# A change to a kernel

A Trainium2 kernel in raw Bass. Each change is traced through the code before it is run; then its result is given, and at the end why.

## The inputs

From the reference program:

~~~python
kernel_name = 'mk_macaron_d1_jaxref_r8_279c5a'
~~~

The reference program's inputs, by name, type and shape:

~~~text
L0_attn_x: float32 [4, 512, 128]
L0_attn_sink_bias: float32 []
L0_attn_Wq: float32 [128, 128]
L0_attn_bq: float32 [128]
L0_attn_Wk: float32 [32, 128]
L0_attn_bk: float32 [32]
L0_attn_Wv: float32 [32, 128]
L0_attn_bv: float32 [32]
L0_attn_Wo: float32 [128, 128]
L0_attn_bo: float32 [128]
L0_ffn_gate_w: float32 [8, 128]
L0_ffn_W1: float32 [8, 128, 512]
L0_ffn_b1: float32 [8, 512]
L0_ffn_W2: float32 [8, 512, 128]
L0_ffn_b2: float32 [8, 128]
L0_ffn_sW1: float32 [128, 512]
L0_ffn_sb1: float32 [512]
L0_ffn_sW2: float32 [512, 128]
L0_ffn_sb2: float32 [128]
~~~

## The kernel

This version passes the check below. Parts that the changes do not touch are left out, as marked.

~~~python
from collections import namedtuple
from contextlib import ExitStack
import concourse.bass as bass
from concourse import mybir
ALU = mybir.AluOpType
ACT = mybir.ActivationFunctionType
AX = mybir.AxisListType
F32 = mybir.dt.float32
F16 = mybir.dt.float16
BF16 = mybir.dt.bfloat16
I32 = mybir.dt.int32
P = 128
WS = 64.0
# ... lines 14 to 16 left out
HT = 8
RT = 23
def units_of(part, ph, *which):
    if part == "S":
# ... lines 21 to 27 left out
for part, *which in ORDER:
    added = [] if part == "none" else units_of(part, *which)
    UNITS += added
    STEP += range(NSTEP, NSTEP + len(added))
    NSTEP += which[0] if part == "none" else len(added)
# ... lines 33 to 43 left out
PE_AT = {
# ... lines 45 to 49 left out
    ('xtr', 1, 3): 34.52, ('xtr', 1, 4): 35.51, ('xtr', 1, 5): 36.51, ('att_tr', 0): 38.01, ('qk', 0): 39.01,
    ('att_tr', 1): 40.01, ('v', 0): 40.02, ('xtr', 1, 6): 40.51, ('qk', 1): 42.01, ('scores', 0, 0): 42.02,
    ('scores', 0, 1): 42.51, ('v', 1): 43.01, ('xtr', 1, 7): 44.51, ('scores', 1, 0): 45.01, ('scores', 1, 1): 45.02,
# ... lines 53 to 57 left out
    ('qk', 2): 64.51, ('xtr', 2, 3): 64.52, ('v', 2): 64.53, ('att_tr', 3): 66.51, ('xtr', 2, 4): 66.52,
    ('xtr', 2, 5): 67.01, ('scores', 2, 0): 67.51, ('qk', 3): 68.01, ('scores', 2, 1): 69.01, ('v', 3): 69.02,
    ('xtr', 2, 6): 69.03, ('scores', 3, 0): 72.01, ('scores', 3, 1): 72.02, ('pt', 2, 0): 73.01, ('pv', 2, 0): 74.01,
# ... lines 61 to 66 left out
    ('xtr', 3, 10): 110.51, ('xtr', 3, 11): 110.52,}
ACT_AT = {
    ('hi_w', 0): 0.8, ('hi_w', 1): 0.81, ('hi_w', 2): 1.8, ('hi_w', 3): 1.81, ('hi_w', 4): 2.8, ('hi_w', 5): 2.81,
    ('tanh', 0): 3.01, ('hi_w', 6): 3.8, ('hi_w', 7): 3.81, ('xevict', 0, 0): 7.02, ('xevict', 0, 1): 8.01,
    ('xevict', 0, 2): 9.02, ('w_hi',): 12.6, ('xevict', 0, 3): 13.51, ('xevict', 0, 4): 13.52,
    ('xevict', 0, 5): 13.53, ('tanh', 1): 14.6, ('xevict', 0, 6): 18.01, ('xevict', 0, 7): 20.01,
# ... lines 73 to 85 stand in the diff
    ('xevict', 3, 0): 92.01, ('xevict', 3, 1): 93.01, ('xevict', 3, 2): 96.51, ('xevict', 3, 3): 96.52,
    ('xevict', 3, 4): 96.53, ('xevict', 3, 5): 101.01, ('xevict', 3, 6): 102.01, ('xevict', 3, 7): 104.51,
    ('xevict', 3, 8): 105.51, ('xevict', 3, 9): 107.01, ('xevict', 3, 10): 110.51, ('xevict', 3, 11): 110.52,}
DVE_AT = {
    ('gap', 0): 0, ('w1_lo', 0): 0.1, ('place', 0): 0.2, ('tiles', 0): 0.3, ('w1_lo', 1): 0.35, ('final', 0): 0.4,
    ('w1_lo', 2): 0.54, ('w1_lo', 3): 0.56, ('w1_lo', 4): 0.58, ('w1_lo', 5): 0.6, ('w1_lo', 6): 0.62,
    ('w1_lo', 7): 0.64, ('lo', 2): 1, ('lo', 3): 1.05, ('wo',): 6, ('gates', 0): 7, ('evict', 1, 0): 9.6,
# ... lines 93 to 108 stand in the diff
    ('shift', 7): 80.17, ('lo', 7): 81.52, ('evict', 3, 2): 82.09, ('evict', 3, 3): 82.095, ('pick', 3): 83.13,
    ('gap', 3): 84.44, ('place', 3): 85.15, ('gates', 3): 89.37, ('tiles', 3): 89.45, ('final', 3): 90.14,
    ('comb', 2, 0): 91.67, ('comb', 2, 1): 95.54, ('comb', 3, 0): 131, ('comb', 3, 1): 131.2,}
POOL_AT = {
    ('att_pow', 0): 36.67, ('att_pow', 1): 37.85, ('xres', 0): 38.81, ('xres', 1): 39.26, ('pow', 4): 47.71,
    ('pow', 5): 50.45, ('att_pow', 2): 61.96, ('xres', 2): 63.65, ('xres', 3): 64.48, ('att_pow', 3): 64.75,
# ... lines 115 to 120 left out
MB = 4
# ... lines 122 to 125 left out
def ring_uses():
    first = [("gate",)] + [("tr", 0, q) for q in range(4)] + [("logits", 0)]
    use, k = {}, 0
    for stage in first + in_order(PE_AT):
        use[stage] = k
        k += 2 if stage[0] in ("qk", "scores", "pt") else 1
    return use
USE = ring_uses()
def macaron_kernel(nc, x_in, sink_in, wq_in, bq_in, wk_in, bk_in, wv_in, bv_in, wo_in, bo_in,
                   gate_in, w1_in, b1_in, w2_in, b2_in, sw1_in, sb1_in, sw2_in, sb2_in, out):
    NBLK, BT, D = x_in.shape
    E, _, F = w1_in.shape
    NE = E + 1
    SHARED = E
    TT = BT // P
# ... lines 141 to 144 left out
    KVD = wk_in.shape[0]
    HD = 16
    G = KVD // HD
    HG = D // HD // G
    WIN = 32
    STRIPS = BT // WIN
    HS = STRIPS // 2
    KW = 2 * WIN
    VC = HD + 2
    NS = G * HS
    assert D == P and NT == 2 * HT and RT == 2 * HTOK // P + E - 1 and TT == 4 and FC == 4
    with ExitStack() as ctx:
        def sb(name, shape, dt=F32):
            return ctx.enter_context(nc.sbuf_tensor(name, shape, dt))
        def sem(name):
            return ctx.enter_context(nc.semaphore(name))
        xr = [nc.dram_tensor(f"xr{ph}", (HTOK, 2 * D), F16).ap() for ph in range(4)]
        yd = [nc.dram_tensor(f"yd{ph}", (2 * HTOK + SLOTS, D), F32).ap() for ph in range(4)]
        bd = nc.dram_tensor("bd", (2, NE, D), F16).ap()
        z = ctx.enter_context(nc.psum_tensor("z", [P, 2, BT], F32))
        y = ctx.enter_context(nc.psum_tensor("y", [P, 2, BT], F32))
        m = ctx.enter_context(nc.psum_tensor("m", [P, MB, BT], F32))
        x = sb("x", [P, NT, D])
# ... lines 168 to 175 stand in the diff
        w1_tile = sb("w1_tile", [P, WR, WW + FC])
        sw1 = sb("sw1", [P, 2 * FC, P], F16)
        w2 = sb("w2", [P, NE, FC, D])
        wb2 = sb("wb2", [2, NE, D], F16)
        b_raw, b_hi, b_lo = sb("b_raw", [NE, D]), sb("b_hi", [NE, D], F16), sb("b_lo", [NE, D], F16)
        b1_raw = sb("b1_raw", [E * FC, P])
        sb1_raw, sb1 = sb("sb1_raw", [FC, P]), sb("sb1", [P, FC])
        xs = [sb(f"xs{h}", [P, HT, 2 * D], F16) for h in range(2)]
        xt = [sb(f"xt{h}", [P, 2, HT * P], F16) for h in range(2)]
        XR, XT, HB, YR = 8, 3, 4, 8
        PAIRS = (RT + 1) // 2
        xg = sb("xg", [P, XR, 2 * D], F16)
        xgt = sb("xgt", [P, XT, 2, 2, P], F16)
        h32 = sb("h32", [P, HB, BT])
        ysb = sb("ysb", [P, YR, D])
        ident, ident16, identb = sb("ident", [P, P]), sb("ident16", [P, P], F16), sb("identb", [P, P], BF16)
        upper16, ones16 = sb("upper16", [P, P], F16), sb("ones16", [P, P], F16)
        coli, col, col16 = sb("coli", [P, P], I32), sb("col", [P, P]), sb("col16", [P, P], F16)
        rowi, row_q, row_h = sb("rowi", [P, 3], I32), sb("row_q", [P, 1]), sb("row_h", [P, 1])
        gate_raw = sb("gate_raw", [E, D])
        gate_hi, gate_lo = sb("gate_hi", [P, E], F16), sb("gate_lo", [P, E], F16)
        lg = sb("lg", [P, HT, E])
        pair, before = sb("pair", [P, HT, E, E]), sb("before", [P, E, E])
        rank, chosen = sb("rank", [P, HT, E]), sb("chosen", [P, 2, HT, E])
        sel16 = sb("sel16", [P, HT, E], F16)
# ... lines 201 to 206 left out
        at_lane = sb("at_lane", [P, 2 * HT, P], F16)
        at_tile = sb("at_tile", [P, 2 * HT, RT])
        told = sb("told", [P, 2 * HT, 3, RT], F16)
# ... lines 210 to 212 left out
        te = sb("te", [P, 4, RT], I32)
        from_row, to_row = sb("from_row", [P, 4, RT], I32), sb("to_row", [P, 4, RT], I32)
        lsel, lpair = sb("lsel", [P, 2, HT, E]), sb("lpair", [P, 2, HT])
        gap, th, s_gate = sb("gap", [P, HT]), sb("th", [P, HT]), sb("s_gate", [P, 4, 2, HT])
        wq_raw, wk_raw, wo_raw = sb("wq_raw", [P, D]), sb("wk_raw", [P, D]), sb("wo_raw", [P, D])
# ... lines 218 to 232 stand in the diff
        mx, mxs = sb("mx", [P, NS]), sb("mxs", [P, NS])
        pt = sb("pt", [P, 2, G, HS // 2, P])
        den, rden = sb("den", [P, HS // 2, G, 2]), sb("rden", [P, HS // 2, G, 2])
        o32 = sb("o32", [P, HS, G, HD])
        ot = sb("ot", [P, 2, BT])
# ... lines 238 to 242 left out
        xn = sb("xn", [P, NR, TT, D])
        x_loaded = [sem(f"x_loaded{b}") for b in range(NBLK)]
        w1_loaded = [sem(f"w1_loaded{e}") for e in range(NE)]
        w2_loaded = [sem(f"w2_loaded{e}") for e in range(NE)]
        gate_loaded, b_loaded, aw_loaded = sem("gate_loaded"), sem("b_loaded"), sem("aw_loaded")
        made, dve_made, rows_made = sem("made"), sem("dve_made"), sem("rows_made")
        b_hi_done, b_split, b_stored, b_ready, b1_ready = sem("b_hi_done"), sem("b_split"), sem("b_stored"), sem("b_ready"), sem("b1_ready")
        gate_hi_done, gate_ready = sem("gate_hi_done"), sem("gate_ready")
        w_hi_done, w_split, w1_hi_done, w1_split = sem("w_hi_done"), sem("w_split"), sem("w1_hi_done"), sem("w1_split")
        wo_ready, aw_hi_done, aw_ready, masks_made = sem("wo_ready"), sem("aw_hi_done"), sem("aw_ready"), sem("masks_made")
        m_ready, m_done = sem("m_ready"), [sem(f"m_done{k}") for k in range(MB)]
        z_ready, gelu_done, unit_done = sem("z_ready"), sem("gelu_done"), sem("unit_done")
        y_used = [sem("y_used0"), sem("y_used1")]
        w1_copied = [sem(f"w1_copied{k}") for k in range(WR)]
        n_stats, n_aggr, n_var, n_rstd, n_nmr, n_xn = (
            sem(n) for n in ("n_stats", "n_aggr", "n_var", "n_rstd", "n_nmr", "n_xn"))
        pre_hi_done, pre_lo_done = sem("pre_hi_done"), sem("pre_lo_done")
        rows_stored = [sem(f"rows_stored{ph}") for ph in range(4)]
        router = [sem(f"router{ph}") for ph in range(4)]
        sel_ready, told_ready, rows_known, te_ready, th_ready = (
            sem(n) for n in ("sel_ready", "told_ready", "rows_known", "te_ready", "th_ready"))
        gap_ready, s_ready = sem("gap_ready"), sem("s_ready")
        gathered = [sem(f"gathered{k}") for k in range(XR)]
# ... lines 266 to 272 stand in the diff
        xres_done, stored = sem("xres_done"), sem("stored")
        def bank(k):
            return m[:, k % MB, :]
        def bank16(k):
            return m[:, k % MB, 0:BT // 2].bitcast(F16)
        def w1_part(e, part):
            return w1[:, e, 0:WW].bitcast(F16)[:, part * FC * P:(part + 1) * FC * P].rearrange("p (c f) -> p c f", f=P)
        def moved(eng, k):
            eng.wait_ge(m_done[k % MB], k // MB + 1)
        def bank_free(pe, k):
            if k >= MB:
                moved(pe, k - MB)
# ... lines 285 to 292 left out
        NORMS = [("pre", b) for b in range(NBLK)] + [("pre" if s[0] == "stats" else "att", s[1]) for s in in_order(
            {s: at for s, at in DVE_AT.items() if s[0] in ("stats", "att_stats")})]
        def strided(ap, offset, dims):
            return bass.AP(ap.tensor, offset, dims)
        AW_LOADS = 2 * G + 7
        block = ctx.enter_context(nc.Block())
        @block.sync
        def _(sp):
# ... lines 301 to 304 left out
            def load_w2(e):
                src = sw2_in if e == SHARED else w2_in[e]
                sp.dma_start(w2[:, e], src.rearrange("(c p) h -> p c h", p=P)).then_inc(w2_loaded[e], 16)
# ... lines 308 to 315 left out
            def load_attention():
                sp.dma_start(wq_raw[:, :], wq_in).then_inc(aw_loaded, 16)
                for g in range(G):
                    r = g * HG * HD
                    sp.dma_start(wk_raw[r:r + HG * HD, :], strided(wk_in, g * HD * D, [[0, HG], [D, HD], [1, D]]))\
                        .then_inc(aw_loaded, 16)
                    sp.dma_start(bk[r:r + HG * HD, :], strided(bk_in, g * HD, [[0, HG], [1, HD], [1, 1]]))\
                        .then_inc(aw_loaded, 16)
                sp.dma_start(wv_raw[:, :], wv_in).then_inc(aw_loaded, 16)
                sp.dma_start(wo_raw[:, :], wo_in).then_inc(aw_loaded, 16)
                sp.dma_start(bq[:, :], bq_in.rearrange("(p a) -> p a", a=1)).then_inc(aw_loaded, 16)
                sp.dma_start(bv[:, :], strided(bv_in, 0, [[0, P], [1, KVD]])).then_inc(aw_loaded, 16)
                sp.dma_start(bo[:, :], strided(bo_in, 0, [[0, P], [1, D]])).then_inc(aw_loaded, 16)
                sp.dma_start(sink[:, :], strided(sink_in, 0, [[0, P], [1, 1]])).then_inc(aw_loaded, 16)
# ... lines 330 to 394 left out
        def _(pool):
# ... lines 396 to 399 left out
            def gather(r):
# ... lines 401 to 404 left out
                if r >= XR:
                    old = UNITS[ROUTED[r - XR]]
                    pool.wait_ge(m_ready, USE[("xtr", old.ph, old.i // 2)] + 1)
# ... lines 408 to 416 left out
            def residual(b):
                pool.wait_ge(combined, b + 1)
                pool.tensor_tensor(xres[:, b % 2], x[:, tiles_of(b)],
                                   bo[:, :].unsqueeze(1).broadcast_to([P, TT, D]), ALU.add).then_inc(xres_done, 1)
# ... lines 421 to 470 left out
        def _(pe):
            experts = {}
            def first_routed(u):
# ... lines 474 to 483 left out
                for c in range(FC):
                    part = to[:, c * P:(c + 1) * P]
# ... lines 486 to 510 left out
            def second_routed(u):
# ... lines 512 to 515 left out
                for c in range(FC):
                    pe.matmul(to, h32[:, u % HB, c * P:(c + 1) * P],
                              w2[:, bass.ds(e, 1), c, :].rearrange("p a d -> p (a d)"), start=(c == 0), stop=False,
                              skip_group_check=True)
                pe.matmul(to, ones16[0:2, :], wb2[:, bass.ds(e, 1), :].rearrange("p a d -> p (a d)"), start=False, stop=True,
                          skip_group_check=True).then_inc(unit_done, 1)
            def second_shared(u):
# ... lines 523 to 532 left out
                if c == FC - 1:
                    if u == FC - 1:
                        pe.wait_ge(b_ready, 16)
                    op = pe.matmul(to.rearrange("p (t d) -> p t d", d=D), ones16[0:2, :],
                                   wb2[:, SHARED, :].unsqueeze(1).broadcast_to([2, TT, D]), start=False, stop=True,
                                   skip_group_check=True)
# ... lines 539 to 547 left out
            def three(to, a_hi, a_lo, b_hi, b_lo, start=True, stop=True):
                pe.matmul(to, a_hi, b_hi, start=start, stop=False, skip_group_check=True)
                pe.matmul(to, a_hi, b_lo, start=False, stop=False, skip_group_check=True)
                return pe.matmul(to, a_lo, b_hi, start=False, stop=stop, skip_group_check=True)
            def turn_tokens(ph, q):
# ... lines 553 to 560 left out
                op.then_inc(m_ready, 1)
            def turn_rows(ph, q):
# ... lines 563 to 571 left out
                op.then_inc(m_ready, 1)
            def logits(ph):
# ... lines 574 to 579 left out
                for t in range(HT):
                    cols = slice(t * P, (t + 1) * P)
                    op = three(bank(k)[:, t * E:(t + 1) * E], xt[ph % 2][:, 0, cols], xt[ph % 2][:, 1, cols],
                               gate_hi[:, :], gate_lo[:, :], start=(t == 0))
                op.then_inc(m_ready, 1)
            def positions(ph):
# ... lines 586 to 588 left out
                pe.matmul(bank(k)[:, 0:HT * E], upper16[:, :], sel16[:, :, :].rearrange("p t e -> p (t e)"), start=True,
                          stop=False, skip_group_check=True)
                for t in range(HT):
                    op = pe.matmul(bank(k)[:, (t + 1) * E:(HT + 1) * E].rearrange("p (t e) -> p t e", e=E),
                                   ones16[:, :], sel16[:, t, :].unsqueeze(1).broadcast_to([P, HT - t, E]),
                                   start=False, stop=(t == HT - 1), skip_group_check=True)
                op.then_inc(m_ready, 1)
            def tell_slots(ph):
# ... lines 597 to 599 left out
                for n in range(2 * HT):
                    op = pe.matmul(bank(k)[:, 0:3 * RT], at_lane[:, n, :], told[:, n, :, :].rearrange("p a j -> p (a j)"),
                                   start=(n == 0), stop=(n == 2 * HT - 1), skip_group_check=True)
                op.then_inc(m_ready, 1)
            def turn_weights():
                k = USE[("turn_w",)]
                bank_free(pe, k)
                pe.wait_ge(aw_loaded, 16 * AW_LOADS)
# ... lines 608 to 611 left out
                pe.transpose(bank(k)[:, AW:AW + P], wo_perm[:, :], ident[:, :]).then_inc(m_ready, 1)
            def turn_attended(b):
# ... lines 614 to 619 left out
                op.then_inc(m_ready, 1)
            def queries_keys(b):
                k = USE[("qk", b)]
                bank_free(pe, k)
                bank_free(pe, k + 1)
                moved(pe, USE[("att_tr", b)])
                if b == 0:
                    pe.wait_ge(aw_ready, 1)
                xh, xl = xa_hi[:, b % 2, WIN:], xa_lo[:, b % 2, WIN:]
                three(bank(k), aw_hi[:, 0:P], aw_lo[:, 0:P], xh, xl).then_inc(m_ready, 1)
                three(bank(k + 1), aw_hi[:, P:2 * P], aw_lo[:, P:2 * P], xh, xl).then_inc(m_ready, 1)
            def values(b):
                k = USE[("v", b)]
                bank_free(pe, k)
                moved(pe, USE[("att_tr", b)])
                if b == 0:
                    pe.wait_ge(aw_ready, 1)
                for j in range(HS):
                    for par in range(2):
                        at = slice(j * KW + par * WIN, j * KW + par * WIN + KW)
                        op = three(m[par * KW:(par + 1) * KW, k % MB, j * KVD:(j + 1) * KVD],
                                   xa_hi[:, b % 2, at], xa_lo[:, b % 2, at],
                                   aw_hi[:, 2 * P:AW], aw_lo[:, 2 * P:AW], start=(j == 0))
                op.then_inc(m_ready, 1)
            def scores(b, hf):
                k = USE[("scores", b, hf)]
# ... lines 646 to 651 stand in the diff
                for i in range(HS):
# ... lines 653 to 663 stand in the diff
                for g in range(G):
                    k = USE[("pt", b, hf)] + g
                    bank_free(pe, k)
                    for j in range(HS // 2):
                        at = g * HS * KW + j * 2 * KW
                        op = pe.transpose(bank(k)[:, j * P:(j + 1) * P], probs[:, b % 2, hf, at:at + 2 * KW], ident[:, :])
                    op.then_inc(m_ready, 1)
            def outputs(b, hf):
# ... lines 672 to 674 left out
                for g in range(G):
                    moved(pe, USE[("pt", b, hf)] + g)
                    for j in range(HS // 2):
                        at = (j * G + g) * 2 * VC
                        jj = hf * (HS // 2) + j
                        op = pe.matmul(bank(k)[:, at:at + 2 * VC], pt[:, hf, g, j, :],
                                       v32[:, b % 2, jj, g, :, :].rearrange("p a c -> p (a c)"),
                                       start=(j == 0 and g == 0), stop=True, skip_group_check=True)
                op.then_inc(m_ready, 1)
            def project(b):
# ... lines 685 to 687 left out
                for t in range(TT):
                    cols = slice(t * P, (t + 1) * P)
                    op = pe.matmul(bank(k)[:, cols], ot[:, b % 2, cols], wo[:, :], start=(t == 0), stop=True,
                                   skip_group_check=True)
                op.then_inc(m_ready, 1)
            def extras(n, second):
                for stage in in_order(PE_AT):
                    if int(2 * PE_AT[stage] // 1) != 2 * n + second:
                        continue
                    name, arg = stage[0], stage[1:]
# ... lines 698 to 711 left out
                    if name == "qk":
# ... lines 713 to 715 left out
                    if name == "scores":
                        scores(*arg)
# ... lines 718 to 728 left out
            pe.transpose(bank(0)[:, E + FC:E + FC + E * FC], b1_raw[:, :], ident[0:E * FC, 0:E * FC]).then_inc(m_ready, 1)
# ... lines 730 to 740 left out
        def _(act):
            def gelu(u):
# ... lines 743 to 745 left out
                if UNITS[u].routed:
                    r = ROUTED.index(u)
                    act.wait_ge(w1_copied[r % WR], 16 * (r // WR + 1))
                    bias = w1_tile[:, r % WR, WW:]
                    for c in range(FC):
                        cols = slice(c * P, (c + 1) * P)
                        op = act.activation(h32[:, u % HB, cols], z[:, u % 2, cols], ACT.Gelu, bias=bias[:, c:c + 1],
                                            scale=1 / WS)
                    op.then_inc(gelu_done, 1)
                else:
                    c = UNITS[u].c
                    act.activation(h32[:, u % HB, :], z[:, u % 2, :], ACT.Gelu, bias=sb1[:, c:c + 1], scale=1 / WS)\
                        .then_inc(gelu_done, 1)
            def rows_out(u):
# ... lines 760 to 763 left out
                act.activation(ysb[:, r % YR, :], y[:, Y_USE[u] % 2, 0:D], ACT.Copy).then_inc(y_used[Y_USE[u] % 2], 1)
            def split_shared_hi():
                act.wait_ge(w1_loaded[SHARED], 16)
                act.activation(sw1[:, 0:FC, :], w1_raw[:, SHARED].rearrange("p (c f) -> p c f", f=P), ACT.Copy, scale=WS)\
                    .then_inc(w_hi_done, 1)
            def split_hi(e):
                act.wait_ge(w1_loaded[e], 16)
                act.activation(w1_part(e, 0), w1_raw[:, e].rearrange("p (c f) -> p c f", f=P), ACT.Copy, scale=WS)\
                    .then_inc(w1_hi_done, 1)
            def normalized(kind, b):
# ... lines 774 to 777 left out
                if n >= NR:
                    old, ob = NORMS[n - NR]
                    if old == "att":
                        act.wait_ge(m_ready, USE[("att_tr", ob)] + 1)
                    else:
                        act.wait_ge(pre_lo_done, ob + 1)
                for t in range(TT):
                    op = act.activation(xn[:, s, t, :], x[:, T + t, :], ACT.Identity, bias=nmr[:, s, t:t + 1],
                                        scale=rstd[:, s, t:t + 1])
                op.then_inc(n_xn, 1)
            def pre_hi(g):
# ... lines 789 to 793 left out
                act.activation(xs[ph % 2][:, TT * j:TT * (j + 1), 0:D], xn[:, n % NR], ACT.Copy).then_inc(pre_hi_done, 1)
            def evict_rows(ph, q):
                k = USE[("xtr", ph, q)]
                n = min(2, RT - 2 * q)
                act.wait_ge(m_ready, k + 1)
                if ph > 0 or q >= XT:
                    old_ph, old_q = divmod(ph * PAIRS + q - XT, PAIRS)
                    act.wait_ge(z_ready, routed_at(old_ph, min(2 * old_q + 1, RT - 1)) + 1)
                act.activation(xgt[:, (ph * PAIRS + q) % XT, 0:n].rearrange("p t k d -> p (t k d)"), bank16(k)[:, 0:2 * n * P], ACT.Copy)\
                    .then_inc(m_done[k % MB], 1)
            def attended_hi(b):
# ... lines 805 to 830 stand in the diff
                act.activation(at, at, ACT.Exp).then_inc(exp_done, 1)
            def probs_turned(b, hf):
                k = USE[("pt", b, hf)]
                for g in range(G):
                    act.wait_ge(m_ready, k + g + 1)
                    if b >= 1:
                        act.wait_ge(m_ready, USE[("pv", b - 1, hf)] + 1)
                    act.activation(pt[:, hf, g].rearrange("p j k -> p (j k)"), bank(k + g), ACT.Copy)\
                        .then_inc(m_done[(k + g) % MB], 1)
            def tanh(ph):
                act.wait_ge(gap_ready, ph + 1)
                if ph > 0:
                    act.wait_ge(s_ready, ph)
                act.activation(th[:, :], gap[:, :], ACT.Tanh, scale=0.5).then_inc(th_ready, 1)
            def turned_weights_hi():
                k = USE[("turn_w",)]
# ... lines 847 to 853 stand in the diff
                        continue
                    name, arg = stage[0], stage[1:]
                    if name == "xevict":
                        evict_rows(*arg)
                    if name == "xn":
                        normalized("pre", *arg)
                        pre_hi(*arg)
                    if name == "att_xn":
# ... lines 862 to 871 stand in the diff
                        probs_turned(*arg)
                    if name == "tanh":
                        tanh(*arg)
                    if name == "w_hi":
                        turned_weights_hi()
# ... lines 877 to 885 left out
            act.wait_ge(m_ready, 1)
            act.activation(sb1[:, :], bank(0)[:, E:E + FC], ACT.Copy)
            act.activation(w1[:, :, WW:], bank(0)[:, E + FC:E + FC + E * FC].rearrange("p (e c) -> p e c", c=FC),
                           ACT.Copy).then_inc(b1_ready, 1)
            act.activation(gate_hi[:, :], bank(0)[:, 0:E], ACT.Copy, scale=WS).then_inc(gate_hi_done, 1)
            act.wait_ge(b_loaded, 2 * 16)
            act.activation(b_hi[:, :], b_raw[:, :], ACT.Copy).then_inc(b_hi_done, 1)
# ... lines 893 to 907 left out
        def _(dve):
# ... lines 909 to 917 left out
            def statistics(kind, b):
# ... lines 919 to 933 left out
                dve.tensor_scalar(ve[:, s], mv[:, s, :, 1], EPS, None, ALU.add).then_inc(n_var, 1)
# ... lines 935 to 946 left out
            def evict_tokens(ph, q):
                k = USE[("tr", ph, q)]
                dve.wait_ge(m_ready, k + 1)
# ... lines 950 to 952 left out
                op.then_inc(m_done[k % MB], 1)
            def add_shared(u):
# ... lines 955 to 959 left out
                dve.scalar_tensor_tensor(x[:, tiles_of(b), :], y[:, use % 2, :].rearrange("p (t d) -> p t d", d=D), 0.5,
                                         x[:, tiles_of(b), :], ALU.mult, ALU.add).then_inc(y_used[use % 2], 1)
                x_last[b] = (y_used[use % 2], use // 2 + 1)
            def pick_experts(ph):
                k = USE[("logits", ph)]
                dve.wait_ge(m_ready, k + 1)
                if ph == 0:
                    dve.wait_ge(made, 5)
                dve.tensor_scalar(lg[:, :, :], bank(k)[:, 0:HT * E].rearrange("p (t e) -> p t e", e=E), 1 / WS, None,
                                  ALU.mult).then_inc(m_done[k % MB], 1)
# ... lines 970 to 975 left out
                if ph > 0:
                    dve.wait_ge(m_ready, USE[("pos", ph - 1)] + 1)
                dve.tensor_scalar(sel16[:, :, :], rank[:, :, :], 1.5, None, ALU.is_lt).then_inc(sel_ready, 1)
            def chosen_gap(ph):
# ... lines 980 to 987 left out
                dve.tensor_tensor(gap[:, :], lpair[:, 0], lpair[:, 1], ALU.subtract).then_inc(gap_ready, 1)
            def place_pairs(ph):
                k = USE[("pos", ph)]
                dve.wait_ge(m_ready, k + 1)
# ... lines 992 to 998 left out
                dve.tensor_tensor(posb[:, :, :], pos, base[:, :].unsqueeze(1).broadcast_to([P, HT, E]), ALU.add)\
                    .then_inc(m_done[k % MB], 1)
                moved(dve, k)
                chained(dve.tensor_tensor(slotm[:, :, :, :], chosen[:, :, :, :],
                                          posb[:, :, :].unsqueeze(1).broadcast_to([P, 2, HT, E]), ALU.mult), ph)
                chained(dve.tensor_reduce(slot32[:, :], slotm[:, :, :, :].rearrange("p k t e -> p (k t) e"), AX.X, ALU.add),
# ... lines 1005 to 1008 left out
                chained(dve.tensor_tensor(start[:, :], slot32[:, :], lane[:, :], ALU.subtract), ph)
                if ph > 0:
                    dve.wait_ge(m_ready, USE[("idx", ph - 1)] + 1)
# ... lines 1012 to 1015 left out
                for a in range(2):
                    dve.tensor_tensor(told[:, :, a, :], at_tile[:, :, :],
                                      id32[:, a, :].unsqueeze(2).broadcast_to([P, 2 * HT, RT]), ALU.mult)
                dve.tensor_copy(told[:, :, 2, :], at_tile[:, :, :]).then_inc(told_ready, 1)
            def tile_experts(ph):
                chained(dve.scalar_tensor_tensor(ends[:, :], tiles[:, :], 128.0, base[:, :], ALU.mult, ALU.add), ph)
                chained(dve.tensor_tensor(passed[:, :, :], c128[:, :].unsqueeze(2).broadcast_to([P, RT, E]),
                                          ends[:, :].unsqueeze(1).broadcast_to([P, RT, E]), ALU.is_ge), ph)
                chained(dve.tensor_reduce(count[:, :], passed[:, :, :], AX.X, ALU.add), ph)
                dve.tensor_scalar(te[:, ph], count[:, :], float(E - 1), None, ALU.min).then_inc(te_ready, 1)
            def know_rows(ph):
                k = USE[("idx", ph)]
                dve.wait_ge(m_ready, k + 1)
                chained(dve.scalar_tensor_tensor(padded[:, :], bank(k)[:, 2 * RT:3 * RT], -1.0, pad[:, :], ALU.add, ALU.mult),
                        ph)
                dve.tensor_copy(from_row[:, ph], bank(k)[:, RT:2 * RT])
                dve.tensor_tensor(to_row[:, ph], bank(k)[:, 0:RT], padded[:, :], ALU.add).then_inc(m_done[k % MB], 1)
                moved(dve, k)
                dve.sem_inc(rows_known, 1)
            def gates(ph):
                dve.wait_ge(th_ready, ph + 1)
                dve.tensor_scalar(s_gate[:, ph, 0], th[:, :], 1.0, 0.25, ALU.add, ALU.mult)
                dve.tensor_scalar(s_gate[:, ph, 1], th[:, :], -0.25, 0.25, ALU.mult, ALU.add).then_inc(s_ready, 1)
            def combine(ph, j):
# ... lines 1040 to 1044 left out
                for k in range(2):
                    for t in range(TT * j, TT * (j + 1)):
                        to = x[:, HT * (ph % 2) + t, :]
                        op = dve.scalar_tensor_tensor(to, yc[:, t, k, :], s_gate[:, ph, k, t:t + 1], to, ALU.mult,
                                                      ALU.add)
# ... lines 1050 to 1054 left out
            def split_biases_lo():
                dve.wait_ge(b_hi_done, 1)
                dve.tensor_tensor(b_lo[:, :], b_raw[:, :], b_hi[:, :], ALU.subtract).then_inc(b_split, 1)
            def split_shared_lo():
                dve.wait_ge(w_hi_done, 1)
                dve.scalar_tensor_tensor(sw1[:, FC:, :], w1_raw[:, SHARED].rearrange("p (c f) -> p c f", f=P), WS,
                                         sw1[:, 0:FC, :], ALU.mult, ALU.subtract).then_inc(w_split, 1)
            def split_lo(e):
                dve.wait_ge(w1_hi_done, e + 1)
                dve.scalar_tensor_tensor(w1_part(e, 1), w1_raw[:, e].rearrange("p (c f) -> p c f", f=P), WS, w1_part(e, 0),
                                         ALU.mult, ALU.subtract).then_inc(w1_split, 1)
            def attended_lo(b):
                k = USE[("att_tr", b)]
# ... lines 1068 to 1086 stand in the diff
                dve.wait_ge(m_ready, k + 1)
                src = bank(k)[:, 0:HS * KVD].rearrange("p (j g d) -> p j g d", g=G, d=HD)
                for par in range(2):
                    r = slice(par * KW, (par + 1) * KW)
                    op = dve.scalar_tensor_tensor(
                        v32[r, s, :, :, par, 0:HD], src[r], 1 / WS,
                        bv[r, :].rearrange("p (g d) -> p g d", d=HD).unsqueeze(1).broadcast_to([KW, HS, G, HD]), ALU.mult,
                        ALU.add)
                op.then_inc(m_done[k % MB], 1)
                moved(dve, k)
                dve.sem_inc(v_ready, 1)
            def softmax_less_max(b, hf):
                k = USE[("scores", b, hf)]
                n = 2 * b + hf
                to = probs[:, b % 2, hf]
                dve.wait_ge(m_ready, k + 2)
                for g in range(G):
                    op = dve.tensor_reduce(mx[:, g * HS:(g + 1) * HS],
                                           bank(k + g).rearrange("p (s k) -> p s k", k=KW), AX.X, ALU.max)
# ... lines 1106 to 1109 left out
                if b >= 2:
                    dve.wait_ge(m_ready, USE[("pt", b - 2, hf)] + 2)
                for g in range(G):
                    dve.tensor_tensor(to[:, g * HS * KW:(g + 1) * HS * KW].rearrange("p (s k) -> p s k", k=KW),
                                      bank(k + g).rearrange("p (s k) -> p s k", k=KW),
                                      mxs[:, g * HS:(g + 1) * HS].unsqueeze(2).broadcast_to([P, HS, KW]), ALU.subtract)\
                        .then_inc(m_done[(k + g) % MB], 1)
                dve.tensor_scalar(to[:, NS * KW:PW], mxs[:, :], -1.0, sink[:, 0:1], ALU.mult, ALU.add)\
                    .then_inc(p_ready, 1)
            def outputs_norm(b, hf):
# ... lines 1120 to 1122 left out
                dve.wait_ge(m_ready, k + 1)
                dve.tensor_tensor(den[:, :, :, :], pv[:, :, :, :, HD],
                                  probs[:, b % 2, hf, NS * KW:PW].rearrange("p (g j a) -> p j g a", a=2, g=G), ALU.add)\
# ... lines 1126 to 1129 left out
                for par in range(2):
                    op = dve.tensor_tensor(o32[:, par::2, :, :], pv[:, :, :, par, 0:HD],
                                           rden[:, :, :, par].unsqueeze(3).broadcast_to([P, HS // 2, G, HD]), ALU.mult)
                op.then_inc(m_done[k % MB], 1)
                moved(dve, k)
                if b >= 2 and hf == 0:
                    dve.wait_ge(m_ready, USE[("proj", b - 2)] + 1)
                cols = slice(hf * HS * WIN, (hf + 1) * HS * WIN)
                dve.transpose(ot[:, b % 2, cols], o32[:, :, :, :].rearrange("p s g d -> p (s g d)")).then_inc(ot_ready, 1)
            def add_attended(b):
                k = USE[("proj", b)]
                dve.wait_ge(xres_done, b + 1)
                dve.wait_ge(m_ready, k + 1)
                dve.tensor_tensor(x[:, tiles_of(b)], bank(k).rearrange("p (t d) -> p t d", d=D), xres[:, b % 2], ALU.add)\
                    .then_inc(m_done[k % MB], 1)
                x_last[b] = (m_done[k % MB], k // MB + 1)
            def numbers():
                dve.wait_ge(rows_made, 1)
                dve.tensor_copy(col[:, :], coli[:, :]).then_inc(masks_made, 1)
# ... lines 1149 to 1152 left out
                dve.tensor_scalar(rowi[:, 1:2], rowi[:, 0:1], WIN - 1, None, ALU.bitwise_and)
                dve.tensor_scalar(rowi[:, 2:3], rowi[:, 0:1], HG * HD - HD, None, ALU.bitwise_and).then_inc(masks_made, 1)
            def window_masks():
                dve.wait_ge(masks_made, 2)
                dve.tensor_copy(row_q[:, :], rowi[:, 1:2])
                dve.tensor_copy(row_h[:, :], rowi[:, 2:3]).then_inc(masks_made, 1)
                dve.wait_ge(masks_made, 3)
                dve.tensor_scalar(near[:, :], col[:, 0:KW], row_q[:, :], None, ALU.subtract)
                dve.tensor_scalar(head[:, :], col[:, 0:HG * HD:HD], row_h[:, :], None, ALU.is_equal).then_inc(masks_made, 1)
                dve.wait_ge(masks_made, 4)
                dve.tensor_scalar(late[:, :], near[:, :], float(WIN), MASKED, ALU.is_gt, ALU.mult)
                dve.tensor_scalar(near[:, :], near[:, :], 0.0, MASKED, ALU.is_le, ALU.mult).then_inc(masks_made, 1)
# ... lines 1165 to 1170 stand in the diff
                dve.memset(v32[:, :, :, :, :, :], 0.0).then_inc(masks_made, 1)
# ... lines 1172 to 1180 stand in the diff
            def extras(n):
                for stage in in_order(DVE_AT):
                    if int(DVE_AT[stage] // 1) != n:
                        continue
                    name, arg = stage[0], stage[1:]
                    if name == "stats":
# ... lines 1187 to 1207 left out
                    if name == "wo":
                        dve.wait_ge(aw_loaded, 16 * AW_LOADS)
                        dve.tensor_copy(wo_perm[:, :].rearrange("p (h g d) -> p h g d", h=HG, g=G),
                                        wo_raw[:, :].rearrange("p (g h d) -> p h g d", h=HG, g=G)).then_inc(wo_ready, 1)
                    if name == "w_lo":
                        k = USE[("turn_w",)]
                        dve.wait_ge(aw_hi_done, 2)
                        dve.scalar_tensor_tensor(aw_lo[:, :], bank(k)[:, 0:AW], WS, aw_hi[:, :], ALU.mult, ALU.subtract)\
                            .then_inc(m_done[k % MB], 1)
                        moved(dve, k)
                        dve.sem_inc(aw_ready, 1)
                    if name == "w1_lo":
                        split_lo(*arg)
                    if name == "comb":
                        combine(*arg)
                    if name == "att_stats":
                        statistics("att", *arg)
                    if name == "att_shift":
# ... lines 1226 to 1233 stand in the diff
                        softmax_less_max(*arg)
                    if name == "pv_norm":
                        outputs_norm(*arg)
                    if name == "xadd":
                        add_attended(*arg)
            dve.memset(zero[:, :], 0.0).then_inc(dve_made, 1)
# ... lines 1240 to 1250 left out
            dve.scalar_tensor_tensor(gate_lo[:, :], bank(0)[:, 0:E], WS, gate_hi[:, :], ALU.mult, ALU.subtract)\
                .then_inc(m_done[0], 1)
            moved(dve, 0)
            dve.sem_inc(gate_ready, 1)
# ... lines 1255 to 1289 left out
~~~

## The check

Each version is built for the chip and then run in the instruction-level simulator with its race detector on. The run must end, and the outputs must be finite and agree with the reference within bounds. A version can fail by a data race, a semaphore race, a deadlock, NaN or inf, wrong values, a read of memory that it has not written, or a refusal by the build. The simulator fills memory that was never written with NaN and refuses most reads of bytes that still belong to an earlier tile.

## Change 1, to the kernel above

~~~diff
--- before.py
+++ after.py
@@ -73,13 +73,13 @@
     ('xevict', 0, 8): 20.51, ('xevict', 0, 9): 25.51, ('xevict', 0, 10): 26.51, ('xevict', 0, 11): 28.51,
     ('xevict', 1, 0): 28.52, ('xevict', 1, 1): 32.51, ('xevict', 1, 2): 34.51, ('xevict', 1, 3): 34.52,
     ('xevict', 1, 4): 35.51, ('xevict', 1, 5): 36.51, ('att_xn', 0): 36.52, ('att_hi', 0): 37.01,
-    ('att_xn', 1): 37.02, ('qk32', 0): 38.01, ('qkhi', 0): 38.51, ('att_hi', 1): 38.52, ('xevict', 1, 6): 40.01,
-    ('qk32', 1): 42.01, ('qkhi', 1): 42.02, ('xevict', 1, 7): 44.51, ('exp', 0): 44.52, ('pt32', 0, 0): 46.01,
+    ('att_xn', 1): 37.02, ('keys', 0): 38.01, ('att_hi', 1): 38.52, ('xevict', 1, 6): 40.01,
+    ('keys', 1): 42.01, ('xevict', 1, 7): 44.51, ('exp', 0): 44.52, ('pt32', 0, 0): 46.01,
     ('exp', 1): 46.51, ('pt32', 0, 1): 46.52, ('xevict', 1, 8): 46.53, ('xevict', 1, 9): 46.54, ('pt32', 1, 0): 46.55,
     ('pt32', 1, 1): 46.56, ('xn', 4): 47.51, ('xevict', 1, 10): 50.01, ('xn', 5): 50.02, ('xevict', 1, 11): 52.51,
     ('tanh', 2): 54.51, ('xevict', 2, 0): 61.01, ('att_xn', 2): 62.01, ('att_hi', 2): 63.01, ('xevict', 2, 1): 63.02,
-    ('xevict', 2, 2): 63.03, ('qk32', 2): 64.51, ('xevict', 2, 3): 64.52, ('qkhi', 2): 64.53, ('att_xn', 3): 64.54,
-    ('att_hi', 3): 65.51, ('xevict', 2, 4): 67.01, ('xevict', 2, 5): 67.02, ('qk32', 3): 68.01, ('qkhi', 3): 68.51,
+    ('xevict', 2, 2): 63.03, ('keys', 2): 64.51, ('xevict', 2, 3): 64.52, ('att_xn', 3): 64.54,
+    ('att_hi', 3): 65.51, ('xevict', 2, 4): 67.01, ('xevict', 2, 5): 67.02, ('keys', 3): 68.01,
     ('xevict', 2, 6): 69.01, ('exp', 2): 71.51, ('pt32', 2, 0): 73.01, ('exp', 3): 73.51, ('pt32', 2, 1): 73.52,
     ('xevict', 2, 7): 73.53, ('pt32', 3, 0): 75.01, ('xevict', 2, 8): 75.51, ('pt32', 3, 1): 76.01, ('xn', 6): 77.51,
     ('xevict', 2, 9): 79.51, ('xevict', 2, 10): 79.52, ('xevict', 2, 11): 79.53, ('xn', 7): 79.54, ('tanh', 3): 84.51,
@@ -93,16 +93,16 @@
     ('evict', 1, 1): 9.605, ('evict', 1, 2): 10.6, ('evict', 1, 3): 10.605, ('pick', 1): 11.6, ('gap', 1): 11.7,
     ('w_lo',): 12.7, ('place', 1): 14.7, ('gates', 1): 14.9, ('tiles', 1): 17.58, ('final', 1): 19.73,
     ('masks',): 20.5, ('comb', 0, 0): 33.93, ('comb', 0, 1): 34.73, ('att_stats', 0): 35.75, ('att_stats', 1): 36.47,
-    ('att_shift', 0): 37.24, ('att_shift', 1): 38.35, ('att_lo', 0): 38.98, ('split', 0): 40.61, ('att_lo', 1): 42,
-    ('vals', 0): 42.1, ('smax', 0, 0): 42.62, ('split', 1): 43.14, ('smax', 0, 1): 44.26, ('vals', 1): 45.13,
+    ('att_shift', 0): 37.24, ('att_shift', 1): 38.35, ('att_lo', 0): 38.98, ('q_masked', 0): 40.61, ('att_lo', 1): 42,
+    ('vals', 0): 42.1, ('smax', 0, 0): 42.62, ('q_masked', 1): 43.14, ('smax', 0, 1): 44.26, ('vals', 1): 45.13,
     ('smax', 1, 0): 45.53, ('smax', 1, 1): 46.03, ('pv_norm', 0, 0): 46.35, ('pv_norm', 0, 1): 46.77,
     ('pv_norm', 1, 0): 46.89, ('xadd', 0): 47.07, ('stats', 4): 47.27, ('pv_norm', 1, 1): 47.79, ('shift', 4): 48.28,
     ('xadd', 1): 49.13, ('lo', 4): 49.5, ('stats', 5): 49.86, ('evict', 2, 0): 50.51, ('evict', 2, 1): 50.515,
     ('shift', 5): 50.83, ('lo', 5): 52.08, ('evict', 2, 2): 52.6, ('evict', 2, 3): 52.605, ('pick', 2): 53.13,
     ('gap', 2): 54.49, ('place', 2): 55.24, ('gates', 2): 59.46, ('tiles', 2): 59.53, ('final', 2): 60.31,
     ('comb', 1, 0): 60.73, ('att_stats', 2): 61.43, ('att_shift', 2): 62.55, ('comb', 1, 1): 63.66,
-    ('att_lo', 2): 64.2, ('att_stats', 3): 64.35, ('att_shift', 3): 64.98, ('vals', 2): 65.13, ('split', 2): 66.02,
-    ('att_lo', 3): 67.22, ('smax', 2, 0): 68.08, ('split', 3): 69.56, ('smax', 2, 1): 70.66, ('vals', 3): 72.1,
+    ('att_lo', 2): 64.2, ('att_stats', 3): 64.35, ('att_shift', 3): 64.98, ('vals', 2): 65.13, ('q_masked', 2): 66.02,
+    ('att_lo', 3): 67.22, ('smax', 2, 0): 68.08, ('q_masked', 3): 69.56, ('smax', 2, 1): 70.66, ('vals', 3): 72.1,
     ('smax', 3, 0): 72.53, ('smax', 3, 1): 73.15, ('pv_norm', 2, 0): 74.59, ('pv_norm', 2, 1): 76,
     ('pv_norm', 3, 0): 76.51, ('xadd', 2): 76.78, ('stats', 6): 76.91, ('pv_norm', 3, 1): 77.79, ('shift', 6): 78.28,
     ('xadd', 3): 79.06, ('lo', 6): 79.23, ('stats', 7): 79.4, ('evict', 3, 0): 79.77, ('evict', 3, 1): 79.775,
@@ -168,8 +168,8 @@
         stage = sb("stage", [P, NE * F])
         w1_raw = stage[:, :].rearrange("p (e f) -> p e f", f=F)
         yc = stage[:, 0:HT * 2 * D].rearrange("p (t k d) -> p t k d", k=2, d=D)
-        qm = stage[:, HT * 2 * D:HT * 2 * D + BT * HG].bitcast(F16)\
-            .rearrange("p (k s h q) -> p k s h q", k=2, h=HG, q=WIN)
+        qm = [stage[:, HT * 2 * D:HT * 2 * D + BT * HG].rearrange("p (s h q) -> p s h q", h=HG, q=WIN),
+              sb("qm1", [P, STRIPS, HG, WIN])]
         WW = FC * P
         w1 = sb("w1", [P, E, WW + FC])
         WR = 6
@@ -218,15 +218,13 @@
         wo_perm, wv_raw, wo = sb("wo_perm", [P, D]), sb("wv_raw", [KVD, D]), sb("wo", [P, D])
         AW = 2 * P + KVD
         aw_hi, aw_lo = sb("aw_hi", [P, AW], F16), sb("aw_lo", [P, AW], F16)
-        bq, bq4, bk = sb("bq", [P, 1]), sb("bq4", [P, 1]), sb("bk", [P, 1])
+        bq, bk = sb("bq", [P, 1]), sb("bk", [P, 1])
         bv, bo, sink = sb("bv", [P, KVD]), sb("bo", [P, D]), sb("sink", [P, 1])
-        head = sb("head", [P, HG])
+        head, head_scale, head_bias = sb("head", [P, HG]), sb("head_scale", [P, HG]), sb("head_bias", [P, HG])
         near, late, win = sb("near", [P, KW]), sb("late", [P, KW]), sb("win", [P, HS + 1, KW], BF16)
         xa_hi, xa_lo = sb("xa_hi", [P, 2, WIN + BT], F16), sb("xa_lo", [P, 2, WIN + BT], F16)
         xres = sb("xres", [P, 2, TT, D])
-        q32, k32 = sb("q32", [P, BT]), sb("k32", [P, BT])
-        q_hi, q_lo = sb("q_hi", [P, BT], F16), sb("q_lo", [P, BT], F16)
-        k_hi, k_lo = sb("k_hi", [P, 2, WIN + BT], F16), sb("k_lo", [P, 2, WIN + BT], F16)
+        k32 = sb("k32", [P, 2, WIN + BT])
         v32 = sb("v32", [P, 2, HS, G, 2, VC])
         PW = G * HS * KW + NS
         probs = sb("probs", [P, 2, 2, PW])
@@ -266,7 +264,7 @@
         returned = [sem(f"returned{k}") for k in range(YR)]
         yc_loaded = [sem("yc_loaded0"), sem("yc_loaded1")]
         comb_step, combined = sem("comb_step"), sem("combined")
-        xa_hi_done, q_hi_done, q_split, q_ready = sem("xa_hi_done"), sem("q_hi_done"), sem("q_split"), sem("q_ready")
+        xa_hi_done, q_ready = sem("xa_hi_done"), sem("q_ready")
         v_ready, mx_done, mxs_done = sem("v_ready"), sem("mx_done"), sem("mxs_done")
         p_ready, exp_done = sem("p_ready"), sem("exp_done")
         den_done, rden_done, ot_ready = sem("den_done"), sem("rden_done"), sem("ot_ready")
@@ -646,6 +644,7 @@
                 bank_free(pe, k)
                 bank_free(pe, k + 1)
                 pe.wait_ge(q_ready, b + 1)
+                moved(pe, USE[("qk", b)] + 1)
                 for g in range(G):
                     pe.matmul(bank(k + g), identb[:, :], win[:, hf:hf + HS, :].rearrange("p s k -> p (s k)"),
                               start=True, stop=False, skip_group_check=True)
@@ -653,11 +652,9 @@
                     s = hf * HS + i
                     for g in range(G):
                         r = slice(g * HG * HD, (g + 1) * HG * HD)
-                        op = three(bank(k + g)[:, i * KW:(i + 1) * KW],
-                                   qm[r, 0, s, :, :].rearrange("p h q -> p (h q)"),
-                                   qm[r, 1, s, :, :].rearrange("p h q -> p (h q)"),
-                                   k_hi[r, b % 2, s * WIN:s * WIN + KW], k_lo[r, b % 2, s * WIN:s * WIN + KW],
-                                   start=False)
+                        op = pe.matmul(bank(k + g)[:, i * KW:(i + 1) * KW], qm[b % 2][r, s, :, :].rearrange("p h q -> p (h q)"),
+                                       k32[r, b % 2, s * WIN:s * WIN + KW], start=False, stop=True,
+                                       skip_group_check=True)
                 op.then_inc(m_ready, 2)
             def turn_probs(b, hf):
                 pe.wait_ge(exp_done, b + 1)
@@ -805,26 +802,13 @@
                 k = USE[("att_tr", b)]
                 act.wait_ge(m_ready, k + 1)
                 act.activation(xa_hi[:, b % 2, WIN:], bank(k), ACT.Copy).then_inc(xa_hi_done, 1)
-            def queries_keys32(b):
-                k = USE[("qk", b)]
-                if b > 0:
-                    act.wait_ge(q_ready, b)
+            def keys(b):
+                k = USE[("qk", b)] + 1
                 act.wait_ge(m_ready, k + 1)
-                act.activation(q32[:, :], bank(k), ACT.Identity, bias=bq4[:, :], scale=0.25 / WS)\
-                    .then_inc(m_done[k % MB], 1)
-                act.wait_ge(m_ready, k + 2)
-                act.activation(k32[:, :], bank(k + 1), ACT.Identity, bias=bk[:, :], scale=1 / WS)\
-                    .then_inc(m_done[(k + 1) % MB], 1)
-            def queries_keys_hi(b):
-                k = USE[("qk", b)]
-                moved(act, k)
-                moved(act, k + 1)
-                if b > 0:
-                    act.wait_ge(q_ready, b)
                 if b >= 2:
                     act.wait_ge(m_ready, USE[("scores", b - 2, 1)] + 2)
-                act.activation(q_hi[:, :], q32[:, :], ACT.Copy).then_inc(q_hi_done, 1)
-                act.activation(k_hi[:, b % 2, WIN:], k32[:, :], ACT.Copy).then_inc(q_hi_done, 1)
+                act.activation(k32[:, b % 2, WIN:], bank(k), ACT.Identity, bias=bk[:, :], scale=1 / WS)\
+                    .then_inc(m_done[k % MB], 1)
             def exponents(b):
                 act.wait_ge(p_ready, 2 * b + 2)
                 at = probs[:, b % 2].rearrange("p f w -> p (f w)")
@@ -847,7 +831,6 @@
                 act.wait_ge(m_ready, k + 1)
                 act.activation(aw_hi[:, :], bank(k)[:, 0:AW], ACT.Copy, scale=WS).then_inc(aw_hi_done, 1)
                 act.activation(wo[:, :], bank(k)[:, AW:AW + P], ACT.Copy).then_inc(aw_hi_done, 1)
-                act.activation(bq4[:, :], bq[:, :], ACT.Copy, scale=0.25).then_inc(aw_hi_done, 1)
             def extras(n, second):
                 for stage in in_order(ACT_AT):
                     if int(2 * ACT_AT[stage] // 1) != 2 * n + second:
@@ -862,10 +845,8 @@
                         normalized("att", *arg)
                     if name == "att_hi":
                         attended_hi(*arg)
-                    if name == "qk32":
-                        queries_keys32(*arg)
-                    if name == "qkhi":
-                        queries_keys_hi(*arg)
+                    if name == "keys":
+                        keys(*arg)
                     if name == "exp":
                         exponents(*arg)
                     if name == "pt32":
@@ -1068,19 +1049,18 @@
                 dve.wait_ge(xa_hi_done, b + 1)
                 dve.tensor_tensor(xa_lo[:, b % 2, WIN:], bank(k), xa_hi[:, b % 2, WIN:], ALU.subtract)\
                     .then_inc(m_done[k % MB], 1)
-            def split_masked(b):
-                s = b % 2
-                dve.wait_ge(q_hi_done, 2 * b + 2)
-                dve.tensor_tensor(q_lo[:, :], q32[:, :], q_hi[:, :], ALU.subtract)
-                dve.tensor_tensor(k_lo[:, s, WIN:], k32[:, :], k_hi[:, s, WIN:], ALU.subtract).then_inc(q_split, 1)
-                dve.wait_ge(q_split, b + 1)
-                if b > 0:
-                    dve.wait_ge(m_ready, USE[("scores", b - 1, 1)] + 2)
-                for part, src in ((0, q_hi), (1, q_lo)):
-                    for h in range(HG):
-                        op = dve.tensor_scalar(qm[:, part, :, h, :], src[:, :].rearrange("p (s q) -> p s q", q=WIN),
-                                               head[:, h:h + 1], None, ALU.mult)
-                op.then_inc(q_ready, 1)
+            def mask_queries(b):
+                k = USE[("qk", b)]
+                dve.wait_ge(m_ready, k + 1)
+                dve.wait_ge(masks_made, 8)
+                if b >= 2:
+                    dve.wait_ge(m_ready, USE[("scores", b - 2, 1)] + 2)
+                for h in range(HG):
+                    op = dve.tensor_scalar(qm[b % 2][:, :, h, :], bank(k).rearrange("p (s q) -> p s q", q=WIN),
+                                           head_scale[:, h:h + 1], head_bias[:, h:h + 1], ALU.mult, ALU.add)
+                op.then_inc(m_done[k % MB], 1)
+                moved(dve, k)
+                dve.sem_inc(q_ready, 1)
             def keep_values(b):
                 k = USE[("v", b)]
                 s = b % 2
@@ -1165,6 +1145,9 @@
                 dve.wait_ge(masks_made, 5)
                 dve.tensor_tensor(near[:, :], near[:, :], late[:, :], ALU.add).then_inc(masks_made, 1)
                 dve.wait_ge(masks_made, 6)
+                dve.wait_ge(aw_loaded, 16 * AW_LOADS)
+                dve.tensor_scalar(head_scale[:, :], head[:, :], 0.25 / WS, None, ALU.mult)
+                dve.tensor_scalar(head_bias[:, :], head[:, :], bq[:, 0:1], 0.25, ALU.mult, ALU.mult).then_inc(masks_made, 1)
                 dve.tensor_copy(win[:, 1:, :], near[:, :].unsqueeze(1).broadcast_to([P, HS, KW]))
                 dve.tensor_copy(win[:, 0, WIN:], near[:, WIN:])
                 dve.memset(win[:, 0, 0:WIN], MASKED)
@@ -1172,9 +1155,8 @@
                 for s in range(2):
                     dve.memset(xa_hi[:, s, 0:WIN], 0.0)
                     dve.memset(xa_lo[:, s, 0:WIN], 0.0)
-                    dve.memset(k_hi[:, s, 0:WIN], 0.0)
-                    dve.memset(k_lo[:, s, 0:WIN], 0.0)
-                dve.wait_ge(masks_made, 7)
+                    dve.memset(k32[:, s, 0:WIN], 0.0)
+                dve.wait_ge(masks_made, 8)
                 for s in range(2):
                     for par in range(2):
                         dve.memset(v32[par * KW:(par + 1) * KW, s, :, :, par, HD:HD + 1], 1.0)
@@ -1226,8 +1208,8 @@
                         shift("att", *arg)
                     if name == "att_lo":
                         attended_lo(*arg)
-                    if name == "split":
-                        split_masked(*arg)
+                    if name == "q_masked":
+                        mask_queries(*arg)
                     if name == "vals":
                         keep_values(*arg)
                     if name == "smax":
~~~

### Trace

1. The diff, in order.
 - ACT_AT: `qk32`+`qkhi` become one `keys` per block.
 - DVE_AT: `split` becomes `q_masked` at the same places.
 - `qm`: F16 hi/lo pair becomes two fp32 buffers, one in `stage`, one new `qm1`.
 - Buffers: `bq4`, `q32`, `q_hi/q_lo`, `k_hi/k_lo` go; `head_scale`, `head_bias` and a two-slot `k32` come.
 - Semaphores: `q_hi_done`, `q_split` go.
 - `scores`: one fp32 matmul instead of three, plus `moved(pe, USE[("qk", b)] + 1)`.
 - ACT: `keys` evicts only bank qk+1. The third `aw_hi_done` increment goes.
 - DVE: `mask_queries` evicts bank qk. `window_masks` gains an increment, and 7 becomes 8.

2. Shapes. `RT == 2*HTOK/P + E - 1` with RT 23 and HTOK 1024 gives E = 8, NE = 9. BT is 512 (TT = 4), so STRIPS is 16 and HS 8. NT is 16, and `scores` fills `bank(k+g)` for G banks while `ring_uses` gives it 2, so G = 2 and HG = 4. `stage` has 9*512 = 4608 floats. `qm[0]` covers 2048 to 2048+2048 = 4096, and 16*4*32 = 2048 floats match the rearrange. `yc` ends at 2048, so the two do not overlap. The old F16 view covered the same bytes.

3. Does `qm[0]` overwrite `w1_raw` too early? It covers experts 4 to 7. Their last printed reader is `split_lo` on DVE, at 0.58 to 0.64. It waits for the ACT half through `w1_hi_done`, and `q_masked` 0 is at 40.61 on DVE behind them, after its wait for `masks_made` at 8, whose last increment is on a DVE memset at 20.5, later than them. The shared expert lies at 4096 and up, outside the view.

4. Space. Added: `qm1` 8192 B, `k32` 2*544*4 = 4352, two head tables 32. Removed: 4096 for `q32/k32`, 2048 for `q_hi/q_lo`, 4352 for `k_hi/k_lo`, 4 for `bq4`. Net growth is about 2 KiB. The total cannot be formed, since buffer lines are left out.

5. `masks_made` counts. Col gives 1, rowi 2, row_h 3, head 4, near 5, the sum 6, `head_bias` 7, the `v32` zero memset 8. `wait_ge(masks_made, 8)` therefore matches the memset. `head` is read after waiting for 6, although its own increment was 4. `bq` is read after the full `aw_loaded` wait, which the `wo` stage at 6 has passed already. `near` is read into `win` after 6. `head_scale` carries no increment but precedes `head_bias` in the DVE FIFO, and `mask_queries` waits for 8. The Trainium skill's Vector page warns that a [P,1] scalar written just before can be read stale without a semaphore; that wait supplies it.

6. Values. Old: head * (0.25/WS * psum + 0.25*bq). New: psum * (head*0.25/WS) + head*bq*0.25, the same. Keys are psum/WS + bk as before. Operands of the new `tensor_scalar`: one PSUM tensor, two fp32 [P,1] pointers, fp32 SBUF out. The pointer-plus-immediate form of `head_bias` is also taken by the `sink` line. All start at partition 0.

7. The matmul. Stationary `qm[b%2][r, s]` is [64, 128] fp32, moving `k32[r, b%2, s*32 : s*32+64]` is [64, 64] fp32. At s = 0 it reads 0 to 63, at s = 8 it reads 256 to 319, at s = 15 it reads 480 to 543 of 544. Columns i*64 up to 512 fill one bank. The identb matmul has `start=True` on the whole bank, so all bits are set and the fp32 products add. g = 0 and g = 1 use different row halves but different banks, k and k+1, so no row-tile collision.

8. Who wrote `k32` before PE reads? Columns 32 onward: ACT, increment on `m_done[(qk+1)%4]`, waited by the new `moved`. Columns 0 to 31: DVE memsets at 20.5, ahead in the DVE FIFO of the masked op whose `m_done` gates `sem_inc(q_ready)`. `win` precedes the increment to 8. Both are covered through `q_ready >= b+1`.

9. Reuse. `keys(2)` writes slot 0 after `scores(0,1)+2`, and `mask_queries(2)` waits for the same. `scores` raises `m_ready` by 2 on its last matmul, PE matmuls complete in order, so both halves of block 0 have been read. Blocks 0 and 1 use separate slots. The removed `q_ready` waits protected single-buffered `q32/q_hi`, now gone; the removed `scores(b-1,1)` wait protected single `qm`, now double.

10. Semaphore order. Each bank use has one evictor increment: qk by DVE, qk+1 by ACT. Use k cannot start before k-4 moved, so increments on one `m_done` are ordered even with different engines. DVE waits for m_ready k+1, after the first product; PE then writes another bank. No bank is shared at that time.

11. Can the new evictor close a cycle? Number the ring from qk 0 as K: qk0 K,K+1; att_tr1 K+2; v0 K+3; xtr(1,6) K+4; qk1 K+5,K+6; scores(0,0) K+7,K+8; scores(0,1) K+9,K+10. xtr(1,6) needs K from `q_masked` 0, DVE step 40, which needs only qk0. qk1 needs K+1 (`keys` 0) and K+2 (att_lo 1). scores(0,0) needs v0's bank (vals 0) and xevict(1,6). scores(0,1) at PE 42.51 needs K+5 from `q_masked` 1 at DVE 43.14; ahead of it DVE has smax(0,0), satisfied by scores(0,0), already issued. `keys` 1 gives K+6. Of the printed stages none closes a cycle.

12. That wait crosses a step boundary: DVE step 43 releases PE's step 42.51. If the unit work of DVE step 43 preceded the extras and waited for a later PE unit, it would hang. Those loop lines are left out. smax(0,1) at DVE 44 for PE 42.51 shows DVE numbering trailing PE, with no printed conflict.

13. Blocks 2 and 3, from qk2 = L. xtr(2,3) L+2, v2 L+3, att_tr3 L+4 (66.51) needs L: `q_masked` 2 at 66.02. scores(2,0) needs vals 2 and att_lo 3 (67.22). qk3 L+9,L+10 needs xevict(2,4),(2,5). scores(2,1) L+11,L+12 needs smax(2,0). v3 L+13 at 69.02 needs L+9: `q_masked` 3 at 69.56, behind only smax(2,0). This also runs forward.

14. `aw_hi_done` now ends at 2. The printed waiter, `w_lo`, wants 2. `project`'s opening waits are left out; `wo` is the second increment, so nothing printed needs 3.

15. Weighing: no certain fault. The riskiest new access is PE's read of `k32`, closed by `moved(pe, USE[("qk", b)] + 1)`. The remaining doubt is the bank wait of scores(0,1) on DVE step 43, and the space total. The forecast is that the version should pass.

Verdict before the run: it passes the check (chance of passing: 80 in 100).

### Result

The version passed the check.

## Why change 1 passed

A near version deadlocked:

~~~text
DeadlockException: Deadlock detected!
simulate(): machine quiescent with 9 timeline(s) still parked — deadlock:
  Core 0: PE waits for ACT, ACT waits for PE.
  Core 0: PE is stuck at I-5167 (EventSemaphore, just before kernel.py:648): m_done0 (Sem144) is 10 and must be >= 11. ACT I-10408 (Activation, kernel.py:821) would add 1, but comes 31 instructions after I-10367, where ACT is stuck; 24 more instructions would add to it.
  Core 0: ACT is stuck at I-10367 (EventSemaphore, just before kernel.py:748): z_ready (Sem148) is 43 and must be >= 44. PE I-5210 (Matmult, kernel.py:485) would add 1, but comes 35 instructions after I-5167, where PE is stuck; 80 more instructions would add to it.
[cut]
~~~

From that version to this one:

~~~diff
--- before.py
+++ after.py
@@ -169,5 +169,6 @@
         w1_raw = stage[:, :].rearrange("p (e f) -> p e f", f=F)
         yc = stage[:, 0:HT * 2 * D].rearrange("p (t k d) -> p t k d", k=2, d=D)
-        qm = stage[:, HT * 2 * D:HT * 2 * D + BT * HG].rearrange("p (s h q) -> p s h q", h=HG, q=WIN)
+        qm = [stage[:, HT * 2 * D:HT * 2 * D + BT * HG].rearrange("p (s h q) -> p s h q", h=HG, q=WIN),
+              sb("qm1", [P, STRIPS, HG, WIN])]
         WW = FC * P
         w1 = sb("w1", [P, E, WW + FC])
@@ -652,5 +653,5 @@
                     for g in range(G):
                         r = slice(g * HG * HD, (g + 1) * HG * HD)
-                        op = pe.matmul(bank(k + g)[:, i * KW:(i + 1) * KW], qm[r, s, :, :].rearrange("p h q -> p (h q)"),
+                        op = pe.matmul(bank(k + g)[:, i * KW:(i + 1) * KW], qm[b % 2][r, s, :, :].rearrange("p h q -> p (h q)"),
                                        k32[r, b % 2, s * WIN:s * WIN + KW], start=False, stop=True,
                                        skip_group_check=True)
@@ -1052,10 +1053,9 @@
                 k = USE[("qk", b)]
                 dve.wait_ge(m_ready, k + 1)
-                if b > 0:
-                    dve.wait_ge(m_ready, USE[("scores", b - 1, 1)] + 2)
-                else:
-                    dve.wait_ge(masks_made, 8)
+                dve.wait_ge(masks_made, 8)
+                if b >= 2:
+                    dve.wait_ge(m_ready, USE[("scores", b - 2, 1)] + 2)
                 for h in range(HG):
-                    op = dve.tensor_scalar(qm[:, :, h, :], bank(k).rearrange("p (s q) -> p s q", q=WIN),
+                    op = dve.tensor_scalar(qm[b % 2][:, :, h, :], bank(k).rearrange("p (s q) -> p s q", q=WIN),
                                            head_scale[:, h:h + 1], head_bias[:, h:h + 1], ALU.mult, ALU.add)
                 op.then_inc(m_done[k % MB], 1)
~~~

The fragile place is `mask_queries`, which now evicts the query product's PSUM bank. From block 0's `qk` at ring use K, `qk` 1 holds K+5 and K+6, and `scores(0, 1)` takes K+9 and K+10. With MB = 4, `bank_free(pe, k)` in `scores(0, 1)` therefore waits for `mask_queries(1)` to move K+5. This rule comes from the code.

The near version had one `qm`, so `mask_queries(1)` first waited for `USE[("scores", b - 1, 1)] + 2`, the end of `scores(0, 1)` itself. That is a cycle of PE and DVE. PE's parked wait, `m_done0` at 10 needing 11, fits use 40. That is K+5, `qk` 1's first bank: six uses come from `first` in `ring_uses`, and the stages ahead of `qk` 0, with those on left-out `PE_AT` lines taken from their evictions in `ACT_AT` and `DVE_AT`, number 29, so K is 35. The ACT instruction the message names as a later adder fits the eviction in `probs_turned`, which belongs to a later use of bank 0; the increment for use 40 is owed by `mask_queries(1)` on DVE. ACT's parked wait on `z_ready` is then only a consequence of PE standing still. The printed part of the message does not show DVE.

This version gives each parity its own buffer, `qm[b % 2]`, and waits only under `if b >= 2` for `scores(b - 2, 1)`. Block 1 then needs only its product and `masks_made` at 8. Before change 1 the `b - 1` wait was harmless, since `queries_keys32` had already freed both banks on ACT.

On a chip. No chip run of this version is shown, and a pass in the simulator leaves that open.

The trace in hindsight. The forecast was right. Step 11 decided it: it found that `scores(0, 1)` needs K+5 from `q_masked` 1, with only smax(0,0) ahead of it on DVE. Step 9 named the second buffer as what replaces the removed `scores(b-1,1)` wait, though not that the wait would have closed a cycle. Recounted: the K and L ring offsets, 8 increments of `masks_made`, and 2076 bytes of net growth. Step 12 left open the DVE unit work in the left-out loop, and step 4 the space total; the pass settles both for this build. Step 14 rested partly on the left-out opening waits of `project`.

To carry over. When an eviction from a PSUM ring moves into an instruction that also waits to reuse a single SBUF buffer, check whether the stage it waits for itself needs that bank freed, by counting ring uses modulo the number of banks.
